# A change to a kernel

A Trainium2 kernel in raw Bass. Each change is traced through the code before it is run; then its result is given, and at the end why.

## The inputs

From the reference program:

~~~python
kernel_name = 'mk_prb_d1_jaxref_r4_a749c7'
~~~

The reference program's inputs, by name, type and shape:

~~~text
L0_attn_x: float32 [8, 512, 256]
L0_attn_Wq: float32 [256, 1024]
L0_attn_Wk: float32 [256, 1024]
L0_attn_Wv: float32 [256, 1024]
L0_attn_proj: float32 [64, 64]
L0_attn_Wo: float32 [1024, 256]
L0_attn_bo: float32 [256]
L0_ffn_g1: float32 [256]
L0_ffn_g2: float32 [256]
L0_ffn_wq: float32 [256, 256]
L0_ffn_wk: float32 [256, 64]
L0_ffn_wv: float32 [256, 64]
L0_ffn_wo: float32 [256, 256]
L0_ffn_gate: float32 [256, 4]
L0_ffn_w1: float32 [4, 256, 768]
L0_ffn_w2: float32 [4, 768, 256]
L0_ffn_w3: float32 [4, 256, 768]
~~~

## The kernel

This version passes the check below. Parts that the changes do not touch are left out, as marked.

~~~python
from contextlib import ExitStack
import concourse.bass as bass
from concourse import mybir
F32 = mybir.dt.float32
F32R = mybir.dt.float32r
BF16 = mybir.dt.bfloat16
ALU = mybir.AluOpType
ACT = mybir.ActivationFunctionType
AX = mybir.AxisListType.X
P = 128
B, S, D = 8, 512, 256
NJ = S // P
KT = D // P
# ... lines 14 to 16 left out
NH, NKV, HD = 16, 4, 16
NU = NH // 2
# ... lines 19 to 28 left out
NE, HID = 4, 768
NM = HID // P
NTOK = B * S
NN = NTOK // P
# ... lines 33 to 39 left out
class Steps:
    def __init__(self, sem, per):
        self.sem, self.per, self.b, self.k = sem, per, 0, 0
    def start(self, b):
        self.b, self.k = b, 0
    def link(self, eng, ins):
        self.k += 1
        assert self.k <= self.per, "more steps than counted"
        ins.then_inc(self.sem, 1)
        eng.wait_ge(self.sem, self.b * self.per + self.k)
    def end(self):
        assert self.k == self.per, (self.k, self.per)
def first(b):
    return isinstance(b, int) and b == 0
# ... lines 54 to 57 left out
def softmax_attention(nc, x, g1, wq, wk, wv, wo, ident_d, mask_d, cos_d, sin_d, qk_d, y2_d, y2_stored, ident, load_ahead, zero_ahead):
    x_v = x.rearrange("b (j p) d -> b p j d", p=P)
    y2_v = y2_d.rearrange("b (j p) d -> b p j d", p=P)
    qk_v = [d.rearrange("h (T p) t -> p T h t", p=P) for d in qk_d]
    with ExitStack() as ctx:
        def sb(name, shape, dt=F32):
            return ctx.enter_context(nc.sbuf_tensor(name, shape, dt))
        def sem(name):
            return ctx.enter_context(nc.semaphore(name))
        identb = sb("identb", [P, 2, P], BF16)
        maskb = sb("maskb", [P, 2, P], BF16)
        cos = sb("cos", [P, S])
        sin = sb("sin", [P, S])
        g1c = sb("g1c", [P, KT])
        WQ, WK, WV = 2 * D, 4 * 64, NKV * HD
# ... lines 73 to 78 stand in the diff
        vin = sb("vin", [P, 2, NJ])
        inv = sb("inv", [P, 2, NJ])
        vt = sb("vt", [P, NJ])
        sc = sb("sc", [P, NJ])
        mhalf = sb("mhalf", [P, 2 * NJ])
        xr = sb("xr", [P, NJ, D])
        xrT = [sb(f"xrT{i}", [P, KT, S], F32R) for i in range(2)]
        rc = sb("rc", [P, 3, S])
        rs = sb("rs", [P, 3, S])
        raw = rc[:, 0:KT, :]
        causal = sb("causal", [P, S])
        mask = causal[:, S - P:S]
        qk = sb("qk", [P, 2, 3, S], F32R)
        qs = [sb(f"qs{i}", [P, NU, S], F32R) for i in range(2)]
        kp = [sb(f"kp{i}", [P, 2, NKV, S], F32R) for i in range(2)]
        v32 = [sb(f"v32{i}", [P, NJ, NKV, 32]) for i in range(2)]
        vnew = sb("vnew", [P, NJ, NKV, HD])
        maxs = sb("maxs", [P, NJ, NH])
        negT = sb("negT", [NH, S], F32R)
        prob = sb("prob", [P, 2, 4, 1280])
        oT = sb("oT", [P, 2, S])
        rsum = sb("rsum", [P, NJ, 4])
        on2 = sb("on2", [P, NJ, D])
        o2T = [sb(f"o2T{i}", [P, KT, S], F32R) for i in range(2)]
        y2 = sb("y2", [P, NJ, D])
        ones = y2[0:1, 0:2, :].rearrange("p j d -> p (j d)").unsqueeze(1)
        ps = ctx.enter_context(nc.psum_tensor("ps", [P, 8, 512], F32))
        FRONT, MAXB, EXPB, PVB, TAILB = 0, 1, 4, 6, 7
# ... lines 107 to 116 stand in the diff
        roots_ready = sem("roots_ready")
        xr_ready = sem("xr_ready")
        ln_steps = Steps(sem("ln_step"), 7)
        front_psum = sem("front_psum")
        front_evac = sem("front_evac")
        front_hi = sem("front_hi")
        parts_ready = sem("parts_ready")
        parts_steps = Steps(sem("parts_step"), 6)
        parts_stored = sem("parts_stored")
        stacked = [sem(f"stacked{i}") for i in range(2)]
        shift_psum = sem("shift_psum")
        shift_evac = sem("shift_evac")
        v_ready = sem("v_ready")
        max_psum = sem("max_psum")
        max_evac = sem("max_evac")
# ... lines 132 to 138 stand in the diff
        ot_recip = sem("ot_recip")
        ot_evac = sem("ot_evac")
        tail_psum = sem("tail_psum")
        tail_hi = sem("tail_hi")
        tail_evac = sem("tail_evac")
        NF, NM_, NX, NT = 9, 6 * NU, 5 * NU, 4
        STACKS = 1 + 2 * 3 + 2 * 3
# ... lines 146 to 152 left out
        def order(f, m, e, t):
            E = [("exp", u, k) for u in range(NU) for k in range(5)] if e is not None else []
            out, ready = [], []
            rows_at = (9, 10) if e is not None else (6, 7)
            front_at = [rows_at[1] + 2 + (7 * n // 2 if e is not None else 3 * n) + k for n in range(NF) for k in range(2)]
            def quad(n, last=""):
                return [("pv" + last, n, k) for k in range(len(PV_PIECES))] + [("ot" + last, n, 0)]
            def exp():
                if E:
                    _, u, k = E.pop(0)
                    while k == 0 and u % 2 == 0 and any(n <= u // 2 - 2 for _, n, _ in ready):
                        out.append(ready.pop(0))
# ... lines 165 to 170 stand in the diff
                if m is not None:
                    out.append(("max", i // 6, i % 6))
                if t is not None and e is not None and i in LAST_QUAD_AT:
                    out.append(quad(NQ - 1, "_last")[LAST_QUAD_AT.index(i)])
                if m is not None and i == VALUES_AT:
                    out.append(("values", 0, 0))
                if t is not None and i in TAIL_AT:
                    out.append(("tail", *divmod(TAIL_AT.index(i), 2)))
                if f is not None and i in rows_at:
                    out.append(("rows", 0, rows_at.index(i)))
                if i >= (EXP_FROM if m is not None else 3):
                    exp()
                if f is not None and i in front_at:
                    out.append(("front", *divmod(front_at.index(i), 2)))
                elif ready:
                    out.append(ready.pop(0))
                if len(ready) > 3:
                    out.append(ready.pop(0))
            while E:
                exp()
                if ready:
                    out.append(ready.pop(0))
            out += ready
            if m is not None:
                out.append(("shift", 0, 0))
# ... lines 196 to 198 left out
        def quad_batch(what, e, t, par):
            return (t, par) if what.endswith("_last") else (e, 1 - par)
        def front_bank(e, n):
            return ps[:, FRONT if e is not None or n % 2 == 0 else EXPB, :]
        def exp_banks(m):
# ... lines 204 to 209 stand in the diff
                    sp.dma_start(kp[1 - par][r:r + 1, a, :, :].bitcast(F32), ones.broadcast_to([1, NKV, S])).then_inc(ones_loaded[1 - par], 16)
            if f is not None:
                for i, T in enumerate(T_ORDER):
                    sp.wait_ge(parts_ready, 3 * f + 1 + i)
                    sp.dma_start(qk_v[1 - par][:, T, :, :], qk[:, :, T, :].bitcast(F32)).then_inc(parts_stored, 16)
                    if i == 1:
                        load_stacks(sp, f, e, par, 0)
# ... lines 217 to 219 left out
            if m is not None:
                sp.wait_ge(shift_evac, m + 1)
                for a in range(2):
                    r = 64 * a + SHIFT_ROW
                    sp.dma_start(qs[par][r:r + 1, :, :].bitcast(F32),
                                 negT[NU * a:NU * a + NU, :].bitcast(F32)).then_inc(shift_loaded, 16)
            if f is not None:
                load_stacks(sp, f, e, par, 1)
        def load_stacks(sp, f, e, par, half):
            q, k = qs[1 - par][:].bitcast(F32), kp[1 - par][:].bitcast(F32)
            us, gs = slice(4 * half, 4 * half + 4), slice(2 * half, 2 * half + 2)
            if e is not None:
                sp.wait_ge(exp_psum, NX * e + NX // 2 * (half + 1))
            sp.dma_start(q[SHIFT_ROW:SHIFT_ROW + 65:64, us, :],
                         zrow[:].broadcast_to([2, NU // 2, S])).then_inc(stacked[half], 16)
            sp.wait_ge(parts_stored, 16 * (3 * f + 2 + half))
            for a in range(2):
                for r, h in PARTS_Q:
                    src = qk_d[1 - par][h, 0:NH * HD, :].rearrange("(u a c) t -> a c u t", a=2, c=HD)
                    sp.dma_start(q[64 * a + r:64 * a + r + HD, us, :], src[a][:, us, :]).then_inc(stacked[half], 16)
                for r, h in PARTS_K:
                    src = qk_d[1 - par][h, NH * HD:(NH + NKV) * HD, :].rearrange("(g c) t -> c g t", c=HD)
                    sp.dma_start(k[64 * a + r:64 * a + r + HD, a, gs, :], src[:, gs, :]).then_inc(stacked[half], 16)
        def pe_part(pe, f, m, e, t, par):
            for what, n, k in order(f, m, e, t):
                if what == "front":
                    bank = front_bank(e, n)
                    if k:
                        pass
                    elif n and e is None:
                        if n > 1:
                            pe.wait_ge(front_evac, NF * f + (KT if n == KT else n - 1))
                        if n == KT and first(f):
                            pe.wait_ge(weights_ready, 2)
                    elif n:
                        pe.wait_ge(front_evac, NF * f + n)
                    elif m is not None:
                        if not first(m):
                            pe.wait_ge(shift_evac, m)
                        pe.wait_ge(front_evac, NF * f)
                    if n < KT:
                        pe.wait_ge(xr_ready, NJ * f + NJ)
                        for j in (2 * k, 2 * k + 1):
                            last = nc.tensor.transpose(bank[:, j * P:(j + 1) * P], xr[:, j, n * P:(n + 1) * P], ident[:])
                    elif n < 8:
                        T, rot = T_ORDER[(n - 2) // 2], n % 2
                        c = T * P + rot * D if T < 2 else WQ + rot * P
                        w = [wA[i][:, k, c:c + P] for i in range(2)]
                        last = mm3(nc, bank, w[0], w[1], xrT[0][:, k, :], xrT[1][:, k, :], k == 0, k == KT - 1)
                    else:
                        for j in (2 * k, 2 * k + 1):
                            for kt in range(KT):
                                l = [xrT[i][:, kt, j * P:(j + 1) * P] for i in range(2)]
                                w = [wA[i][:, kt, WQ + WK:] for i in range(2)]
                                last = mm3(nc, bank[:, j * WV:(j + 1) * WV], l[0], l[1], w[0], w[1],
                                           kt == 0, kt == KT - 1)
                    if k:
                        last.then_inc(front_psum, 1)
                elif what == "max":
                    j, heads = MUNITS[k]
                    i = 6 * n + k
                    if i == 0 and isinstance(m, int) and m < 2:
                        pe.wait_ge(ones_loaded[par], 32)
                    if i % (6 * NU // 2) == 0:
                        pe.wait_ge(stacked[i // (6 * NU // 2)], 16 * STACKS * (m + 1))
                    if not (first(m) and i < 3):
                        pe.wait_ge(max_evac, NM_ * m + i - 2)
                    w, nh = (j + 1) * P, len(heads)
                    for x, a in enumerate(heads):
                        last = nc.tensor.matmul(ps[:, MAXB + i % 3, x * w:(x + 1) * w], qs[par][:, n, j * P:(j + 1) * P],
                                                kp[par][:, a, n // 2, 0:w], start=(x == 0), stop=(nh == 1))
                    if nh == 2:
                        diag = ps[:, MAXB + i % 3, 0:nh * w].rearrange("p (a k) -> p a k", k=w)[:, :, w - P:w]
                        last = nc.tensor.matmul(diag, identb[:, 0, :], maskb[:], start=False, stop=True)
                    last.then_inc(max_psum, 1)
                elif what == "shift":
                    pe.wait_ge(front_evac, NF * ((f if f is not None else B - 1) + 1))
                    if not first(m):
                        pe.wait_ge(shift_evac, m)
                    pe.wait_ge(max_evac, NM_ * (m + 1))
# ... lines 300 to 302 left out
                elif what == "exp":
# ... lines 304 to 310 left out
                    for a, kt in XUNITS[k]:
                        w = S - kt * P
                        nc.tensor.matmul(ps[:, banks[i % len(banks)], at:at + w], kp[1 - par][:, a, n // 2, kt * P:(kt + 1) * P],
                                         qs[1 - par][:, n, kt * P:], start=(at == 0), stop=False)
                        starts.append(at // P)
# ... lines 316 to 319 left out
                elif what in ("pv", "pv_last"):
                    b, vp = quad_batch(what, e, t, par)
# ... lines 322 to 327 left out
                    for i in PV_PIECES[k]:
                        w = S - i * P
                        for s in range(4):
                            last = nc.tensor.matmul(ps[32 * s:32 * s + 32, PVB, i * P:], v32[vp][:, i, n, :],
# ... lines 332 to 336 left out
                elif what in ("ot", "ot_last"):
                    b, _ = quad_batch(what, e, t, par)
# ... lines 339 to 361 left out
                                       wO[0][:, kt, :], wO[1][:, kt, :], kt == 0, kt == KT - 1)
                    if k:
                        last.then_inc(tail_psum, 1)
        def act_part(act, f, m, e, t, par):
            for what, n, k in order(f, m, e, t):
# ... lines 367 to 372 stand in the diff
                    q = n // 2
                    if n % 2 == 0 and k == 0 and not (first(e) and q < 2):
                        act.wait_ge(pv_done, NQ * e + q - 1)
                    s, banks = 2 * (n % 2), exp_banks(m)
# ... lines 377 to 383 left out
                    nc.scalar.activation(o, w, ACT.Exp, scale=HD ** -0.5).then_inc(exp_done, 1)
                elif what in ("pv", "pv_last") and k == len(PV_PIECES) - 1:
                    b, _ = quad_batch(what, e, t, par)
# ... lines 387 to 389 left out
                    nc.scalar.copy(oT[:, n % 2, :], ps[:, PVB, :]).then_inc(pv_evac, 1)
                elif what == "tail" and n < KT and k:
                    act.wait_ge(tail_psum, NT * t + n + 1)
                    nc.scalar.copy(o2T[0][:, n, :], ps[:, TAILB, :]).then_inc(tail_hi, 1)
        def dve_part(dve, f, m, e, t, par):
            for what, n, k in order(f, m, e, t):
# ... lines 396 to 402 stand in the diff
                    nc.vector.tensor_copy(v32[par][:, :, :, 0:HD], vnew[:]).then_inc(v_ready, 1)
                elif what == "stats" and k < 2:
                    if k == 0:
                        ln_steps.start(f)
                        dve.wait_ge(x_loaded, 16 * (f + 1))
                    for j in (2 * k, 2 * k + 1):
                        last = nc.vector.bn_stats(st[:, j, :], x_sb[:, j, :])
                    ln_steps.link(dve, last)
                    nc.vector.memset(sc[:, 0:1], 0.0)
                elif what == "stats":
                    for j in range(NJ - 1):
                        nc.vector.bn_aggr(mv[:, j, :], st[:, j, :])
                    ln_steps.link(dve, nc.vector.bn_aggr(mv[:, NJ - 1, :], st[:, NJ - 1, :]))
                    var = mv[:, :, 1:2].rearrange("p j o -> p (j o)")
                    ln_steps.link(dve, nc.vector.tensor_scalar(vin[:, 0, :], var, LN_EPS, None, ALU.add))
# ... lines 418 to 423 stand in the diff
                        ln_steps.link(dve, nc.vector.tensor_tensor(sc[:], inv[:, 0, :], inv[:, 1, :], ALU.mult))
                        ln_steps.end()
                    for j in (2 * k, 2 * k + 1):
# ... lines 427 to 433 stand in the diff
                        nc.vector.tensor_tensor(xrT[1][:, n, :], bank, xrT[0][:, n, :].bitcast(F32),
                                                ALU.subtract).then_inc(front_evac, 1)
                    elif n < 8:
                        T, rot = T_ORDER[(n - 2) // 2], n % 2
                        dve.wait_ge(front_psum, NF * f + n + 1)
# ... lines 439 to 442 left out
                    else:
                        dve.wait_ge(front_psum, NF * f + n + 1)
                        nc.vector.tensor_copy(vnew[:], bank[:, 0:NJ * WV].rearrange("p (j g c) -> p j g c", j=NJ, c=HD)
                                              ).then_inc(front_evac, 1)
                elif what == "max":
# ... lines 448 to 455 stand in the diff
                        last = nc.vector.tensor_reduce(maxs[:, j, n:n + NU + 1:NU], scores.rearrange("p (a k) -> p a k", k=w),
                                                       AX, ALU.max)
                    else:
                        c = heads[0] * NU + n
                        last = nc.vector.tensor_tensor_reduce(scores, scores, causal[:, S - w:S], 1.0, -3.0e38,
                                                              ALU.add, ALU.max, maxs[:, j, c:c + 1])
                    last.then_inc(max_evac, 1)
                elif what == "shift":
# ... lines 464 to 467 left out
                elif what in ("ot", "ot_last"):
                    b, _ = quad_batch(what, e, t, par)
                    dve.wait_ge(ot_psum, NQ * b + n + 1)
                    o = ps[:, TAILB, :].rearrange("p (j s c) -> p j s c", j=NJ, s=4)
                    nc.vector.reciprocal(rsum[:], o[:, :, :, HD]).then_inc(ot_recip, 1)
                    dve.wait_ge(ot_recip, NQ * b + n + 1)
                    nc.vector.tensor_tensor(on2[:, :, n * 64:(n + 1) * 64].rearrange("p j (s c) -> p j s c", s=4),
                                            o[:, :, :, 0:HD], rsum[:].unsqueeze(3).broadcast_to([P, NJ, 4, HD]),
                                            ALU.mult).then_inc(ot_evac, 1)
                elif what == "tail" and k:
# ... lines 478 to 481 left out
                    else:
                        dve.wait_ge(tail_psum, NT * t + n + 1)
                        if n == KT and not first(t):
                            dve.wait_ge(y2_stored, 16 * t)
                        j = 2 * (n - KT)
# ... lines 487 to 494 stand in the diff
            for c in range(2):
                nc.vector.tensor_copy(identb[:, c, :], ident[:])
                last = nc.vector.tensor_copy(maskb[:, c, :], mask)
            last.then_inc(weights_ready, 1)
            dve.wait_ge(weights_loaded, 16 * 4)
            for kt in range(KT):
                ins = nc.vector.tensor_scalar(raw[:, kt, 0:D + 2 * WV], raw[:, kt, 0:D + 2 * WV],
# ... lines 502 to 510 stand in the diff
                nc.vector.tensor_copy(hi[:, kt, 0:D], raw[:, kt, 0:D])
                nc.vector.tensor_copy(hi[:, kt, WQ + WK:], raw[:, kt, D + WV:D + 2 * WV])
                for src, at, n in ((qv, D, D), (kv, WQ + P, WV), (kv, WQ + P + WV, WV)):
                    dst = hi[:, kt, at:at + n].rearrange("p (h c) -> p h c", c=HD)
                    nc.vector.tensor_scalar(dst[:, :, 0:8], src[:, :, 8:16], -1.0, None, ALU.mult)
                    nc.vector.tensor_copy(dst[:, :, 8:16], src[:, :, 0:8])
# ... lines 517 to 522 stand in the diff
                kv = raw[:, kt, D:D + WV].rearrange("p (h c) -> p h c", c=HD)
                for src, at, n in ((raw[:, kt, 0:D], 0, D), (raw[:, kt, D:D + WV], WQ, WV),
                                   (raw[:, kt, D:D + WV], WQ + WV, WV), (raw[:, kt, D + WV:D + 2 * WV], WQ + WK, WV)):
                    nc.vector.tensor_tensor(lo[:, kt, at:at + n], src, h32[:, at:at + n], ALU.subtract)
                for src, at, n in ((qv, D, D), (kv, WQ + P, WV), (kv, WQ + P + WV, WV)):
                    dst = lo[:, kt, at:at + n].rearrange("p (h c) -> p h c", c=HD)
                    h = h32[:, at:at + n].rearrange("p (h c) -> p h c", c=HD)
                    nc.vector.scalar_tensor_tensor(out=dst[:, :, 0:8], in0=src[:, :, 8:16], scalar=-1.0, in1=h[:, :, 0:8],
                                                   op0=ALU.mult, op1=ALU.subtract)
                    nc.vector.tensor_tensor(dst[:, :, 8:16], src[:, :, 0:8], h[:, :, 8:16], ALU.subtract)
            nc.vector.tensor_tensor(wO[1][:], on2[:, 0:KT, :], wO[0][:].bitcast(F32), ALU.subtract).then_inc(weights_ready, 1)
# ... lines 534 to 555 stand in the diff
                if i == 0 and not first(f):
                    pool.wait_ge(parts_stored, 16 * 3 * f)
                parts_steps.link(pool, nc.gpsimd.tensor_tensor(qk[:, 0, T, :], rc[:, T, :], rs[:, T, :], ALU.add))
                parts_steps.link(pool, nc.gpsimd.tensor_tensor(rc[:, T, :], rc[:, T, :], rs[:, T, :], ALU.add))
                nc.gpsimd.tensor_tensor(qk[:, 1, T, :], rc[:, T, :], qk[:, 0, T, :].bitcast(F32),
                                        ALU.subtract).then_inc(parts_ready, 1)
            parts_steps.end()
        def program(eng, part):
# ... lines 564 to 567 left out
            for m in range(3, B - 1, 2):
                part(eng, m + 1, m, m - 1, m - 2, 1)
                part(eng, m + 2, m + 1, m, m - 1, 0)
            part(eng, None, B - 1, B - 2, B - 3, 1)
            part(eng, None, None, B - 1, B - 2, 0)
            part(eng, None, None, None, B - 1, 1)
        block = ctx.enter_context(nc.Block())
        @block.sync
        def _(sp):
# ... lines 577 to 579 left out
            sp.dma_start(raw[:, :, 0:D], wq.rearrange("(k p) n -> p k n", p=P)).then_inc(weights_loaded, 16)
            sp.dma_start(raw[:, :, D:D + WV], wk.rearrange("(k p) n -> p k n", p=P)).then_inc(weights_loaded, 16)
            sp.dma_start(raw[:, :, D + WV:D + 2 * WV], wv.rearrange("(k p) n -> p k n", p=P)).then_inc(weights_loaded, 16)
# ... lines 583 to 585 left out
            load_ahead(sp)
            program(sp, sync_part)
        @block.tensor
        def _(pe):
            pe.wait_ge(ident_loaded, 16 * 2)
# ... lines 591 to 601 stand in the diff
            zero_ahead()
            program(dve, dve_part)
def linear_attention(nc, x, wk, wv, wo, bo, sel_d, g2, gate, w1, w2, w3, route, y2_d, xf_d, w_d, out, ident, pblk, qs,
                     plan, ahead_loaded, y2_stored, z_stored, r1_stored, xf_stored, wh_stored, wl_stored):
    def tiles(ap):
        return ap.rearrange("b (j p) d -> b p j d", p=P)
    def rows(ap):
        return ap[0:NTOK, :].rearrange("(b j p) d -> b p j d", p=P, j=NJ)
    x_v, y2_v = tiles(x), tiles(y2_d)
    out_v, xf_v = rows(out), rows(xf_d)
    with ExitStack() as ctx:
        def sb(name, shape, dt=F32):
            return ctx.enter_context(nc.sbuf_tensor(name, shape, dt))
        def sem(name):
            return ctx.enter_context(nc.semaphore(name))
        bob = sb("bob", [P, D])
        mhalf = sb("mhalf2", [P, NJ])
        WQ, WK, WV = ([sb(f"{n}{i}", [P, KT, INNER], F32R) for i in range(2)] for n in ("WQ", "WK", "WV"))
# ... lines 620 to 628 left out
        xnT = [sb(f"xnT{i}", [P, KT, S], F32R) for i in range(2)]
        kf = sb("kf", [P, 2, INNER])
        va = sb("va", [P, 2, NP_, PW])
        rt = sb("rt", [P, 2 * KT * S])
# ... lines 633 to 649 left out
        qf = sb("qf", [P, NP_, S])
        rdT = sb("rdT", [P, S], F32R)
        NQR = 4
        kvf = qs[:, 0:2, :].rearrange("p a (q c) -> p (a q) c", c=P)
        rd, rh = qs[:, 3, :], qs[:, 2, :].bitcast(F32R)
        QS = [sb(f"QS{i}", [P, NP_, S], F32R) for i in range(2)]
        xfT = rt[:, 0:KT * S].rearrange("p (k t) -> p k t", k=KT)
        raw = rt[:, KT * S:KT * S + HID]
        rc = rt[:, KT * S:KT * S + R_IOTA]
# ... lines 659 to 670 left out
        sr, hi, lo = (piece(2 * NN).rearrange("p (n r) -> p n r", r=2) for _ in range(3))
# ... lines 672 to 704 left out
        zeros_ready = sem("zeros2_ready")
# ... lines 706 to 709 left out
        x_loaded = sem("x2_loaded")
# ... lines 711 to 714 left out
        ln_steps = Steps(sem("ln2_step"), 2)
# ... lines 716 to 749 left out
        n_steps = Steps(sem("norm3_step"), 3)
# ... lines 751 to 757 left out
        route_steps = Steps(sem("route_step"), 24)
# ... lines 759 to 768 left out
        plan_steps = Steps(sem("plan_step"), 3)
# ... lines 770 to 798 left out
        def out_bank(e, i):
            return YB if e < B - 1 else RING + i
        def pe_out(pe, e, j):
            if j == 0:
                pe.wait_ge(qs_lo, NP_ * (e + 1))
                pe.wait_ge(kw_lo, NKW * (e + 1))
                if e < B - 1:
                    pe.wait_ge(lg_ready, e + 2)
            elif j == 2 and e < B - 1:
# ... lines 808 to 821 left out
        def pe_part(pe, b, n):
            pe.wait_ge(ring_evac_dve, NRD * b + KT)
            for u in range(16):
                j, w, half = u // 4, (WK, WK, WV, WV)[u % 4], u % 2
                ring_free(pe, b, u)
                for kt in range(KT):
                    l = [xnT[i][:, kt, j * P:(j + 1) * P] for i in range(2)]
                    r = [w[i][:, kt, half * 512:(half + 1) * 512] for i in range(2)]
# ... lines 830 to 949 left out
        def pe_totals(pe):
            pe.wait_ge(tables_made, 2)
            pe.wait_ge(sel_ready, 1)
            pe.wait_ge(qs_ready, NP_ * (B - 1))
# ... lines 954 to 959 left out
        def pe_table(pe, c):
            if c == 0:
                pe.wait_ge(y_evac, 2 * (B - 1))
# ... lines 963 to 968 left out
        def act_turn(act, n):
            for kt in range(KT):
                act.wait_ge(ring_psum, NR * n + kt + 1)
                nc.scalar.copy(xnT[0][:, kt, :], ps[:, RING + kt, :]).then_inc(t_hi, 1)
        def act_high(act, e, p):
            act.wait_ge(qs_ready, NP_ * e + p + 1)
            nc.scalar.copy(QS[0][:, p, :], qs[:, p % NQR, :]).then_inc(qs_hi, 1)
        HIGH_BEFORE = ((), (), (0,), (1,), (2, 3, 4), (5,), (6, 7), ())
        def act_part(act, b, n):
            for j in range(NJ):
                if NJ * b + j >= 2:
                    act.wait_ge(kv_psum, NJ * b + j - 1)
                for h in range(2):
# ... lines 982 to 985 left out
                    nc.scalar.copy(va_heads[:, 8 * (j % 2) + 4 * h:8 * (j % 2) + 4 * h + 4, :, :],
# ... lines 987 to 993 left out
            if n is None:
# ... lines 995 to 997 left out
                nc.scalar.copy(TOT, ps[:, DB, 0:P]).then_inc(tot_ready, 1)
            act.wait_ge(kv_psum, NJ * (b + 1))
            for bank in range(3):
                m = min(3, NP_ - 3 * bank)
                for a in range(2):
                    r, c = slice(LD * a, LD * a + LD), LD * a
                    last = nc.scalar.copy(kvf[r, 3 * bank:3 * bank + m, c:c + LD],
# ... lines 1005 to 1007 left out
            for a in range(2):
                nc.scalar.copy(diagonal(KV[0], a), diagonal(kvt, a)).then_inc(kv_hi, 1)
            act_unit(act, 4 * b + 2)
            for i in range(NKW):
# ... lines 1012 to 1017 left out
                nc.scalar.copy(KW[0][:, 2 * i:2 * i + 2, :], ps[:, DB + i % 2, :].rearrange("p (a d) -> p a d", a=2)
                               ).then_inc(kw_hi, 1)
            act_unit(act, 4 * b + 3)
        def act_xf(act, b, kt):
# ... lines 1022 to 1024 left out
            nc.scalar.copy(xfT[:, kt, :], ps[:, YB, :]).then_inc(xt_evac, 1)
        def act_unit(act, k):
# ... lines 1027 to 1031 left out
            e, kind, half = k // 6, k % 6 // 2, k % 2
            if kind < 2:
                nc.scalar.activation(whi[:], raw, ACT.Copy, scale=g2c[:, half:half + 1])
                nc.scalar.activation(raw, raw, ACT.Copy, scale=g2c[:, half:half + 1]).then_inc(unit_hi, 1)
            else:
                nc.scalar.copy(whi[:], raw).then_inc(unit_hi, 1)
        def pool_unit(pool, k):
# ... lines 1039 to 1043 left out
            nc.gpsimd.tensor_tensor(wlo[:], raw, whi[:].bitcast(F32), ALU.subtract).then_inc(unit_lo, 1)
        def sync_raw(sp, k):
# ... lines 1046 to 1051 left out
            e, kind, half = k // 6, k % 6 // 2, k % 2
            src = w2[e, half * 3 * P:(half + 1) * 3 * P, :].rearrange("(m p) n -> p m n", p=P) if kind == 2 else \
                (w1, w3)[kind][e, half * P:(half + 1) * P, :]
            dst = raw.rearrange("p (m n) -> p m n", n=D) if kind == 2 else raw
            sp.dma_start(dst, src).then_inc(raw_loaded, 16)
        def sync_unit(sp, k):
            if k >= UNITS:
                return
            e, kind, half = k // 6, k % 6 // 2, k % 2
            for h, (t, ready, stored) in enumerate(((whi, unit_hi, wh_stored), (wlo, unit_lo, wl_stored))):
                sp.wait_ge(ready, k + 1)
                if kind == 2:
                    dst = w_d[e, :, W2_AT + (h * NM + 3 * half) * D:W2_AT + (h * NM + 3 * half + 3) * D]
                    sp.dma_start(dst, t[:].bitcast(F32)).then_inc(stored, 16)
                else:
                    at = (h * KT + half) * NC * 512
# ... lines 1068 to 1074 left out
        def act_rd(act, e):
            act.wait_ge(rd_ready, e + 1)
            nc.scalar.copy(rh, rd).then_inc(rd_hi, 1)
        wq_raw = qs[:].rearrange("p a n -> p (a n)").rearrange("p (k n) -> p k n", k=KT)
# ... lines 1079 to 1083 left out
        def dve_stats(dve, n):
            ln_steps.start(n)
            dve.wait_ge(x_loaded, 16 * (n + 1))
# ... lines 1087 to 1115 left out
        def dve_scale(dve, e, p):
# ... lines 1117 to 1119 left out
            nc.vector.tensor_tensor(qs[:, p % NQR, :], ps[:, DB + p % 2, :], qf[:, p, :], ALU.mult).then_inc(qs_ready, 1)
        SCALE_AFTER = ((), (), (), (0, 1, 2), (3,), (4, 5, 6), (7,), ())
        def dve_part(dve, b, n):
# ... lines 1123 to 1166 left out
            for bank in range(3):
                m = min(3, NP_ - 3 * bank)
                sums = ps[:, KVB + bank, 0:m * PW].rearrange("p (q c) -> p q c", c=PW)[:, :, LD:LD + 1]
                last = nc.vector.tensor_tensor(kss[:, 3 * bank:3 * bank + m, :], hm[:, 3 * bank:3 * bank + m, :],
                                               sums.broadcast_to([P, m, CT]), ALU.mult)
# ... lines 1172 to 1218 left out
        def dve_tables(dve):
# ... lines 1220 to 1227 left out
            nc.vector.tensor_copy(nv[:, :, :, 0], rc[:, R_ID:R_ID + NN].unsqueeze(2).broadcast_to([P, NN, 2])
                                  ).then_inc(tables_made, 1)
        def wide(ap):
            return ap.unsqueeze(2).broadcast_to([P, NN, NE])
        def dve_choose(dve):
            s = route_steps
            s.start(0)
            dve.wait_ge(lg_ready, B)
            dve.wait_ge(gate_psum, B)
# ... lines 1237 to 1243 left out
            for r in range(NE):
                if r:
                    last = nc.vector.tensor_tensor(over[:, :, 0:r, r], pr[:, :, r:r + 1].broadcast_to([P, NN, r]),
                                                   pr[:, :, 0:r], ALU.is_gt)
                if r < NE - 1:
                    k = NE - 1 - r
                    last = nc.vector.tensor_tensor(over[:, :, r + 1:NE, r], pr[:, :, r:r + 1].broadcast_to([P, NN, k]),
# ... lines 1251 to 1265 left out
        def dve_place(dve):
# ... lines 1267 to 1269 left out
            s.link(dve, nc.vector.tensor_tensor(full, counts.unsqueeze(2).broadcast_to([P, NE, NN]),
                                                rc[:, R_FULL:R_FULL + NN].unsqueeze(1).broadcast_to([P, NE, NN]), ALU.is_gt))
# ... lines 1272 to 1275 left out
            last = nc.vector.scalar_tensor_tensor(out=slot, in0=ts.unsqueeze(1).broadcast_to([P, NN, NE]), scalar=float(P),
# ... lines 1277 to 1283 left out
            s.link(dve, nc.vector.tensor_scalar(hi, sr, 0.5 - P / 2, 1.0 / P, ALU.add, ALU.mult))
            s.link(dve, nc.vector.tensor_scalar(hi, hi, MAGIC, None, ALU.add))
            s.link(dve, nc.vector.tensor_scalar(hi, hi, MAGIC, None, ALU.subtract))
            s.link(dve, nc.vector.scalar_tensor_tensor(out=lo, in0=hi, scalar=-float(P), in1=sr,
# ... lines 1288 to 1291 left out
        def dve_table(dve, c):
            i = c % 2
            if c == 0:
                dve.wait_ge(kv_psum, NJ * B)
# ... lines 1296 to 1299 left out
            nc.vector.tensor_tensor(eq, iota[:, 0:TILES].unsqueeze(1).broadcast_to([P, CH, TILES]),
                                    chunk(hi, c).unsqueeze(2).broadcast_to([P, CH, TILES]), ALU.is_equal).then_inc(eq_ready, 1)
            nc.vector.tensor_tensor(hot[i], iota.unsqueeze(1).broadcast_to([P, CH, P]),
                                    chunk(lo, c).unsqueeze(2).broadcast_to([P, CH, P]), ALU.is_equal).then_inc(tab_ready, 1)
            dve.wait_ge(eq_ready, c + 1)
            val = nv[:, c * CH // 2:(c + 1) * CH // 2, :, :].rearrange("p n r v -> p (n r) v")
            nc.vector.tensor_tensor(tab[i], eq.unsqueeze(2).broadcast_to([P, CH, 2, TILES]),
                                    val.unsqueeze(3).broadcast_to([P, CH, 2, TILES]), ALU.mult).then_inc(tab_ready, 1)
        def dve_plan(dve):
            s = plan_steps
            s.start(0)
            s.link(dve, nc.vector.tensor_tensor(before_t, iota[:, 0:TILES].unsqueeze(2).broadcast_to([P, TILES, 3]),
                                                ts[:, 1:NE].unsqueeze(1).broadcast_to([P, TILES, 3]), ALU.is_ge))
            s.link(dve, nc.vector.reduce_sum(ef, before_t, AX))
            dve.wait_ge(qs_lo, NP_ * B)
# ... lines 1315 to 1330 left out
        def dve_finish(dve, e):
# ... lines 1332 to 1338 left out
            for p in range(NP_ // 2, NP_):
                dve.wait_ge(qs_hi, NP_ * e + p + 1)
                nc.vector.tensor_tensor(QS[1][:, p, :], qs[:, p % NQR, :], QS[0][:, p, :].bitcast(F32),
# ... lines 1342 to 1348 left out
        def pool_rnorm(pool, b):
            pool.wait_ge(ms_ready, b + 1)
            nc.gpsimd.tensor_tensor(inv3[:], ms[:], mhalf[:], ALU.pow).then_inc(roots3_ready, 1)
            pool.wait_ge(roots3_ready, b + 1)
            pool.wait_ge(r1_stored, 16 * (b + 1))
            nc.gpsimd.tensor_tensor(r1[:], r1[:], inv3[:].unsqueeze(2).broadcast_to([P, NJ, D]), ALU.mult).then_inc(xf_ready, 1)
# ... lines 1355 to 1358 left out
        def pool_norm(pool, n):
            pool.wait_ge(stats_ready, n + 1)
            nc.gpsimd.tensor_tensor(inv[:], vin[:], mhalf[:], ALU.pow).then_inc(roots_ready, 1)
        def pool_bias(pool, b):
            pool.wait_ge(xb_loaded, 16 * (b + 1))
            nc.gpsimd.tensor_tensor(xb[:], xb[:], bob[:].unsqueeze(1).broadcast_to([P, NJ, D]),
                                    ALU.add).then_inc(xb_ready, 1)
        def pool_load(pool, n):
# ... lines 1367 to 1369 left out
            pool.dma_start(xn[:], x_v[n]).then_inc(x_loaded, 16)
# ... lines 1371 to 1388 left out
        def pool_low(pool, e, pairs):
            for p in pairs:
                pool.wait_ge(qs_hi, NP_ * e + p + 1)
                nc.gpsimd.tensor_tensor(QS[1][:, p, :], qs[:, p % NQR, :], QS[0][:, p, :].bitcast(F32),
# ... lines 1393 to 1404 left out
        def sync_part(sp, b, n):
# ... lines 1406 to 1418 left out
            sp.dma_start(xb[:], x_v[b]).then_inc(xb_loaded, 16)
# ... lines 1420 to 1423 left out
        def program(eng, part):
            for b in range(B - 1):
                part(eng, b, b + 1)
            part(eng, B - 1, None)
        block = ctx.enter_context(nc.Block())
        @block.sync
        def _(sp):
# ... lines 1431 to 1434 left out
            sp.wait_ge(y2_stored, 16 * B)
            sync_load(sp, 0)
            sp.dma_start(bob[:], bo.rearrange("(a d) -> a d", a=1).broadcast_to([P, D])).then_inc(bob_loaded, 16)
# ... lines 1438 to 1444 left out
        def _(pe):
# ... lines 1446 to 1469 left out
            pe.wait_ge(zeros_ready, 2)
            program(pe, pe_part)
            pe_finish(pe, B - 1)
        @block.scalar
        def _(act):
            for i, w in enumerate((WQ, WK)):
# ... lines 1476 to 1478 left out
                nc.scalar.copy(qf[:, 0:2, :], ps[:, 0:2, :]).then_inc(turned_copied, 1)
                if i:
                    act.wait_ge(wv_loaded, 16)
                    nc.scalar.copy(WV[0][:], va_k).then_inc(wv_hi_made, 1)
                act.wait_ge(folded, i + 1)
                for kt in range(KT):
                    nc.scalar.copy(w[0][:, kt, :].rearrange("p (b n) -> p b n", b=2),
# ... lines 1486 to 1488 left out
            nc.scalar.copy(WO[0][:], wo_raw).then_inc(wo_hi_made, 1)
            act.wait_ge(lo_made, 2)
            act.wait_ge(pool_lo_made, 1)
            act.wait_ge(zeros_ready, 2)
            act.wait_ge(gate_loaded, 16 * 2)
            program(act, act_part)
            act_finish(act, B - 1)
        @block.gpsimd
        def _(pool):
            nc.gpsimd.memset(mhalf[:], -0.5).then_inc(mhalf_ready, 1)
# ... lines 1499 to 1510 left out
            pool_low(pool, B - 1, range(NP_ // 2))
            pool_z(pool, B - 1)
        @block.vector
        def _(dve):
# ... lines 1515 to 1530 left out
            nc.vector.memset(hm[:], 0.0).then_inc(zeros_ready, 1)
            dve.wait_ge(zeros_ready, 1)
# ... lines 1533 to 1535 left out
            last.then_inc(zeros_ready, 1)
            dve.wait_ge(zeros_ready, 2)
# ... lines 1538 to 1560 left out
            dve_finish(dve, B - 1)
def experts(nc, ident, xf_d, w_d, out, plan, z_stored, r1_stored, xf_stored, wh_stored, wl_stored):
    idx, wts, eoff, need = plan
    with ExitStack() as ctx:
        def sb(name, shape, dt=F32):
            return ctx.enter_context(nc.sbuf_tensor(name, shape, dt))
        def sem(name):
            return ctx.enter_context(nc.semaphore(name))
# ... lines 1569 to 1574 left out
        NX, NY = 4, 3
# ... lines 1576 to 1687 left out
        def act_x(act, i):
# ... lines 1689 to 1691 left out
            nc.scalar.copy(xT[0][i % 2][:], ps[:, XB, 0:D].rearrange("p (k t) -> p k t", k=KT)).then_inc(x_hi, 1)
        def act_tiles(act):
            act_x(act, 0)
            for s in range(NS + 2):
# ... lines 1696 to 1701 left out
                if 1 <= s <= NS:
# ... lines 1703 to 1706 left out
                    nc.scalar.copy(hT[0][k % NHR][:], ps[:, TB + k % 2, 0:2 * P]).then_inc(h_hi, 1)
# ... lines 1708 to 1753 left out
        def _(pool):
            nc.gpsimd.memset(xt[NX - 1], 0.0).then_inc(pad_zero, 1)
            pool.wait_ge(xf_stored, 16 * B)
            pool.wait_ge(pad_stored, 16 * 2)
            pool.wait_ge(z_stored, 16 * B)
            pool.wait_ge(r1_stored, 16 * B)
# ... lines 1760 to 1772 left out
def build(nc, t, out):
    qk_d = [nc.dram_tensor(f"qk_scratch{i}", (2, 3 * P, S), F32).ap() for i in range(2)]
    y2_d = nc.dram_tensor("y2_scratch", (B, S, D), F32).ap()
    xf_d = nc.dram_tensor("xf_scratch", (NTOK + P, D), F32).ap()
    w_d = nc.dram_tensor("w_scratch", (NE, P, W2_AT + 2 * NM * D), F32).ap()
    with ExitStack() as ctx:
        ident, pblk, qs = (ctx.enter_context(nc.sbuf_tensor(name, shape, F32))
                           for name, shape in (("ident", [P, P]), ("pblk", [P, P]), ("qs", [P, 4, S])))
        plan = [qs[:, 0, i * 72:i * 72 + TILES].bitcast(dt) for i, dt in
                enumerate((mybir.dt.uint32, F32, mybir.dt.int32, mybir.dt.int32))]
        pblk_zero, ahead_loaded, y2_stored, z_stored, r1_stored, xf_stored, wh_stored, wl_stored = (
            ctx.enter_context(nc.semaphore(name)) for name in ("pblk_zero", "ahead_loaded", "y2_stored", "z_stored", "r1_stored",
                                                               "xf_stored", "wh_stored", "wl_stored"))
        def load_ahead(sp):
            sp.dma_start(qs[:].rearrange("p a n -> p (a n)").rearrange("p (k n) -> p k n", k=KT),
# ... lines 1788 to 1796 left out
        linear_attention(nc, t['L0_attn_x'], t['L0_attn_Wk'], t['L0_attn_Wv'], t['L0_attn_Wo'], t['L0_attn_bo'], t['sel'],
                         t['L0_ffn_g2'], t['L0_ffn_gate'], t['L0_ffn_w1'], t['L0_ffn_w2'], t['L0_ffn_w3'], t['route'],
                         y2_d, xf_d, w_d, out, ident, pblk, qs, plan, ahead_loaded,
                         y2_stored, z_stored, r1_stored, xf_stored, wh_stored, wl_stored)
        experts(nc, ident, xf_d, w_d, out, plan, z_stored, r1_stored, xf_stored, wh_stored, wl_stored)
def constants():
# ... lines 1803 to 1810 left out
    inv_freq = (np.float32(1.0) / np.float32(10000.0) ** (np.arange(0, HD, 2, dtype=np.float32) / np.float32(HD)))
    angle = (np.arange(S, dtype=np.float32)[:, None] * inv_freq.astype(np.float32)[None, :]).astype(np.float32)
    angle = np.tile(np.concatenate([angle, angle], axis=-1).T, (P // HD, 1))
# ... lines 1814 to 1831 left out
def kernel(**inputs):
# ... lines 1833 to 1843 left out
    return r.results[0]["out"][:NTOK].reshape(B, S, D)
~~~

## The check

Each version is built for the chip and then run in the instruction-level simulator with its race detector on. The run must end, and the outputs must be finite and agree with the reference within bounds. A version can fail by a data race, a semaphore race, a deadlock, NaN or inf, wrong values, a read of memory that it has not written, or a refusal by the build. The simulator fills memory that was never written with NaN and refuses most reads of bytes that still belong to an earlier tile.

## Change 1, to the kernel above

~~~diff
--- before.py
+++ after.py
@@ -73,6 +73,7 @@
         wA = [sb(f"wA{i}", [P, KT, WQ + WK + WV], F32R) for i in range(2)]
         wO = [sb(f"wO{i}", [P, KT, D], F32R) for i in range(2)]
         zrow = sb("zrow", [2, 1, S])
+        zcol = sb("zcol", [P, 1])
         x_sb = sb("x_sb", [P, NJ, D])
         st = sb("st", [P, NJ, 6])
         mv = sb("mv", [P, NJ, 2])
@@ -107,10 +108,11 @@
         ident_loaded = sem("ident_loaded")
         consts_loaded = sem("consts_loaded")
         weights_loaded = sem("weights_loaded")
-        pool_prep = Steps(sem("pool_prep_step"), 2)
+        pool_prep = Steps(sem("pool_prep_step"), 1)
         dve_prep = Steps(sem("dve_prep_step"), 2)
         weights_ready = sem("weights_ready")
         zeros_ready = sem("zeros_ready")
+        pool_ready = sem("pool_ready")
         ones_loaded = [sem(f"ones_loaded{i}") for i in range(2)]
         x_loaded = sem("x_loaded")
         stats_ready = sem("stats_ready")
@@ -132,7 +134,6 @@
         shift_loaded = sem("shift_loaded")
         exp_psum = sem("exp_psum")
         exp_done = sem("exp_done")
-        causal_zero = sem("causal_zero")
         pv_done = sem("pv_done")
         pv_evac = sem("pv_evac")
         ot_psum = sem("ot_psum")
@@ -165,6 +166,12 @@
                     out.append(("exp", u, k))
                     if k == 2 and u and u % 2 == 0:
                         ready.extend(quad(u // 2 - 1))
+            if first(m):
+                out.append(("values", 0, 0))
+                out += [("stats", 0, k) for k in range(3)] + [("rows", 0, k) for k in range(2)]
+                out += [("front", n, k) for n in range(NF) for k in range(2)]
+                out += [("max", i // 6, i % 6) for i in range(NM_)]
+                return out + [("shift", 0, 0)]
             for i in range(NM_):
                 if f is not None and i in STATS_AT:
                     out.append(("stats", 0, STATS_AT.index(i)))
@@ -204,6 +211,7 @@
             return (EXPB, EXPB + 1) if m is not None else (EXPB, EXPB + 1, MAXB, MAXB + 1, MAXB + 2)
         def sync_part(sp, f, m, e, t, par):
             if f is not None and e is None:
+                sp.wait_ge(pool_ready, 2)
                 sp.wait_ge(zeros_ready, 2 - par)
                 for a in range(2):
                     r = 64 * a + SHIFT_ROW
@@ -367,6 +375,8 @@
                 if what == "front" and n < KT and k:
                     act.wait_ge(front_psum, NF * f + n + 1)
                     nc.scalar.copy(xrT[0][:, n, :], front_bank(e, n)).then_inc(front_hi, 1)
+                    if first(f) and n == KT - 1:
+                        zero_stacks(1)
                 elif what == "exp":
                     i = 5 * n + k
                     act.wait_ge(exp_psum, NX * e + i + 1)
@@ -396,7 +406,7 @@
                 bank = front_bank(e, n)
                 if what == "values":
                     if first(m):
-                        dve.wait_ge(zeros_ready, 1)
+                        dve.wait_ge(pool_ready, 2)
                     if not (isinstance(m, int) and m < 2):
                         dve.wait_ge(pv_done, NQ * (m - 1))
                     dve.wait_ge(front_evac, NF * (m + 1))
@@ -418,6 +428,8 @@
                     ln_steps.link(dve, nc.vector.reciprocal(vt[:], vin[:, 0, :]))
                     ln_steps.link(dve, nc.vector.tensor_tensor(vt[:], vt[:], var, ALU.mult))
                     nc.vector.tensor_scalar(vin[:, 1, :], vt[:], RMS_EPS, None, ALU.add).then_inc(stats_ready, 1)
+                    if first(f):
+                        prepare_weights(dve)
                 elif what == "rows":
                     if k == 0:
                         dve.wait_ge(roots_ready, f + 1)
@@ -427,7 +439,7 @@
                         nc.vector.tensor_scalar(xr[:, j, :], x_sb[:, j, :], mv[:, j, 0:1], sc[:, j:j + 1],
                                                 ALU.subtract, ALU.mult).then_inc(xr_ready, 1)
                     if first(f) and k:
-                        prepare_weights(dve)
+                        split_weights()
                 elif what == "front" and k:
                     if n < KT:
                         dve.wait_ge(front_hi, KT * f + n + 1)
@@ -448,8 +460,6 @@
                     j, heads = MUNITS[k]
                     i = 6 * n + k
                     dve.wait_ge(max_psum, NM_ * m + i + 1)
-                    if first(m) and i == 0:
-                        dve.wait_ge(causal_zero, 1)
                     w = (j + 1) * P
                     scores = ps[:, MAXB + i % 3, 0:w * len(heads)]
                     if len(heads) == 2:
@@ -487,8 +497,8 @@
                         nc.vector.tensor_copy(y2[:, j:j + 2, :],
                                               ps[:, TAILB, :].rearrange("p (j d) -> p j d", j=2)).then_inc(tail_evac, 1)
         def zero_stacks(i):
-            nc.gpsimd.memset(qs[i][:].bitcast(F32), 0.0)
-            nc.gpsimd.memset(kp[i][:].bitcast(F32), 0.0).then_inc(zeros_ready, 1)
+            nc.scalar.copy(qs[i][:].rearrange("p u t -> p (u t)"), zcol[:].broadcast_to([P, NU * S]))
+            nc.scalar.copy(kp[i][:].rearrange("p a g t -> p (a g t)"), zcol[:].broadcast_to([P, 2 * NKV * S])).then_inc(zeros_ready, 1)
         def prepare_weights(dve):
             dve.wait_ge(ident_loaded, 16 * 2)
             dve.wait_ge(consts_loaded, 16 * 3)
@@ -502,9 +512,6 @@
                                               g1c[:, kt:kt + 1], None, ALU.mult)
             dve_prep.link(dve, ins)
             hi, lo = wA
-            q = raw[:, :, 0:D]
-            def halves(ap):
-                return ap.rearrange("p k (h c) -> p k h c", c=HD)
             for kt in range(KT):
                 qv = raw[:, kt, 0:D].rearrange("p (h c) -> p h c", c=HD)
                 kv = raw[:, kt, D:D + WV].rearrange("p (h c) -> p h c", c=HD)
@@ -517,6 +524,8 @@
                 for at in (WQ, WQ + WV):
                     nc.vector.tensor_copy(hi[:, kt, at:at + WV], raw[:, kt, D:D + WV])
             dve_prep.link(dve, nc.vector.tensor_copy(wO[0][:], on2[:, 0:KT, :]))
+        def split_weights():
+            hi, lo = wA
             for kt in range(KT):
                 h32 = hi[:, kt, :].bitcast(F32)
                 qv = raw[:, kt, 0:D].rearrange("p (h c) -> p h c", c=HD)
@@ -534,22 +543,12 @@
         def pool_part(pool, f, m, e, t, par):
             if f is None:
                 return
-            if not first(f):
-                pool.wait_ge(xr_ready, NJ * f)
-                pool.dma_start(x_sb[:], x_v[f]).then_inc(x_loaded, 16)
             pool.wait_ge(stats_ready, f + 1)
             nc.gpsimd.tensor_tensor(inv[:].rearrange("p a j -> p (a j)"), vin[:].rearrange("p a j -> p (a j)"),
                                     mhalf[:], ALU.pow).then_inc(roots_ready, 1)
-            if first(f):
-                nc.gpsimd.memset(causal[:, 0:S - P], 0.0).then_inc(causal_zero, 1)
-                nc.gpsimd.memset(ones, 1.0)
-                for i in range(2):
-                    nc.gpsimd.memset(v32[i][:], 0.0)
-                pool_prep.link(pool, nc.gpsimd.memset(zrow[:], 0.0))
-                for i in range(2):
-                    nc.gpsimd.memset(v32[i][:, :, :, HD:HD + 1], 1.0)
-                zero_stacks(0)
-                zero_stacks(1)
+            if f < B - 1:
+                pool.wait_ge(xr_ready, NJ * f + NJ)
+                pool.dma_start(x_sb[:], x_v[f + 1]).then_inc(x_loaded, 16)
             parts_steps.start(f)
             for i, T in enumerate(T_ORDER):
                 pool.wait_ge(front_evac, NF * f + 2 * i + 4)
@@ -591,11 +590,21 @@
             program(pe, pe_part)
         @block.scalar
         def _(act):
+            act.wait_ge(pool_ready, 1)
+            zero_stacks(0)
             program(act, act_part)
         @block.gpsimd
         def _(pool):
-            pool_prep.link(pool, nc.gpsimd.memset(mhalf[:], -0.5))
             pool.dma_start(x_sb[:], x_v[0]).then_inc(x_loaded, 16)
+            nc.gpsimd.memset(zcol[:], 0.0).then_inc(pool_ready, 1)
+            nc.gpsimd.memset(mhalf[:], -0.5)
+            for i in range(2):
+                nc.gpsimd.memset(v32[i][:], 0.0)
+            pool_prep.link(pool, nc.gpsimd.memset(causal[:, 0:S - P], 0.0))
+            for i in range(2):
+                nc.gpsimd.memset(v32[i][:, :, :, HD:HD + 1], 1.0)
+            nc.gpsimd.memset(ones, 1.0)
+            nc.gpsimd.memset(zrow[:], 0.0).then_inc(pool_ready, 1)
             program(pool, pool_part)
         @block.vector
         def _(dve):
~~~

### Trace

1. The hunks, in order.
   - `zcol` [P,1] is added.
   - `pool_prep` drops to one step. `pool_ready` arrives and `causal_zero` goes.
   - `order` gains a `first(m)` branch: values, stats, rows, front, max, shift.
   - `sync_part` also waits `pool_ready` 2 before the `ones` DMA.
   - ACT runs `zero_stacks(1)` after its front copy n=1 of batch 0.
   - DVE "values" waits `pool_ready` 2 instead of `zeros_ready` 1.
   - `prepare_weights` moves to the end of stats. `split_weights` takes its second half, after rows.
   - The `causal_zero` wait in max is removed.
   - `zero_stacks` becomes two ScalarE copies of `zcol`.
   - The x load of f+1 moves to after the pow of f. The Pool memsets move ahead of `program`.

2. Is there space for `zcol`? Bytes per partition:
   - identb+maskb 1024, cos+sin 4096, wA 13312, wO 4096, zrow 2048, x_sb 4096: 28672.
   - xr 4096, xrT 8192, rc+rs 12288, causal 2048, qk 12288: 67584.
   - qs 32768, kp 32768, v32 4096, vnew 1024, maxs 256, negT 2048, prob 40960: 181504.
   - oT, on2, y2 4096 each and o2T 8192: 201984.
   - st 96, mv, vin, inv and mhalf 32 each, vt, sc 16 each, rsum 64, g1c 8: about 330.
   - Outer ident, pblk 1024 and qs 8192: about 211,530 in all.

   The Trainium skill's SBUF page gives about 208 KiB usable. `zcol` adds 4 bytes, or a few tens if padded, against a margin of about 1,200. It fits. The semaphore count is unchanged: one added, one removed.

3. Pool prologue. The x DMA is issued, then `memset(zcol).then_inc(pool_ready, 1)`, mhalf, v32 zeros, and causal through `pool_prep.link`. That is k=1 against per=1, so the assertion holds and Pool waits for 1. The v32 ones column follows its zeros behind that wait, as does `ones`, and zrow raises `pool_ready` to 2. The pow reads mhalf, written before the waited causal memset on the same partitions and so the same cores. Partition 0 of y2 holds `ones`, and zrow's completion joins all eight cores. Value 2 therefore covers causal, v32, ones and zrow.

4. ACT zeroing. ACT waits `pool_ready` 1, which only zcol's memset supplies. `qs[i]` flattens to [128,4096], as 8·512, and `kp[i]` to 2·4·512 = 4096. The input is a step-0 read of an SBUF column and the output is F32R, as in the existing `nc.scalar.copy(xrT[0]...)`. ScalarE may write SBUF, and 4096 is under its 64K free limit. The increment sits on the second copy. ScalarE's queue is strict FIFO, so the qs copy precedes it.

5. Can a DMA reach `qs[1]`/`kp[1]` before their zeros? For f=4 the code gives par 1, so even f fills stack 0 and f=1 has par 0. Sync then waits `zeros_ready` 2 - 0 = 2 before writing `kp[1]`, and every `load_stacks` for f=1 comes later on that sequencer. For f=0 it waits for 1, stack 0. ACT raises 1 before `program` and 2 after front n=1, k=1 of f=0. That copy depends only on `front_psum`, hence on xr, and PE does not wait on zeros for f=0 fronts. No circle forms. PE's first max waits `ones_loaded` and `stacked`, both raised by DMAs behind sync's zero waits.

6. Weight preparation on DVE. After stats k=2 of f=0, `stats_ready` is signalled before `prepare_weights` begins, so Pool can compute roots meanwhile. Preparation waits ident 32, consts 48 and weights 64, all DMA counts. The scaling link and the `wO[0]` link make the two counted `dve_prep` steps. The second link waits out the hi writes. `split_weights` then reads hi, raw, on2 and wO[0], binds its own `hi, lo`, and each kt binds qv, kv and h32. The removed `q` and `halves` have no printed use. `weights_ready` gets 1 from maskb and 2 from `wO[1]`, and PE waits for 2 at n=KT. raw aliases rc, and DVE's front n≥2 writes come after split in its stream, needing PE products that themselves needed weights_ready 2.

7. Does the new `first(m)` order deadlock? Here m=0, f=1, e=t=None. DVE values waits `pool_ready` 2 and `front_evac` 9, both supplied in the f=0 part. Stats of f=1 waits `x_loaded` 32. Pool issues that load in f=0 after `xr_ready` 4, which DVE's f=0 rows give. Rows of f=1 wait `roots_ready` 2, and Pool's pow needs only `stats_ready` 2, coming before its `xr_ready` 8 wait. PE front n=0 waits `front_evac` 9; n=1 follows; n=2 waits 9+2; n=8 waits 9+7. DVE evacuates each in the same sequence. PE's max then waits `stacked`, whose two halves for batch 0 are loaded in sync's f=0 part. Sync's `shift_evac` 1 wait in the f=1 part follows its f=1 stores and, of the stack loads, precedes only half 1 of batch 1, not needed by max of batch 0. All wait edges point backwards.

8. Buffers under the reordering. values reads vnew before the f=1 front n=8 overwrites it, with DVE's `ln_steps` waits of the f=1 stats between the two, having waited for the completed evacuation. xr of f=0 was transposed before DVE's f=0 front evacuations, so rows of f=1 are safe. PSUM: fronts alternate banks 0 and 4 and max uses 1 to 3; n=0 waits for all nine f=0 evacuations, so n=1 finds bank 4 drained. Max i<3 has no evacuation wait, but banks 1 to 3 are unused until then. Shift waits `front_evac` 18, and f=2's front waits `shift_evac` 1. DVE's rc waits for f≥1 are left out and unaltered by the hunks.

9. The removed `causal_zero`: does max still see zeroed columns? DVE emits values first in that branch, waiting `pool_ready` 2, and Pool itself waited on the causal memset before zrow. `dve.wait_ge(pool_ready, 2)` covers it. The constant DMA writes only the other slice, used as `mask`.

10. The x_sb prefetch. For f=1 the wait is `xr_ready` 8, for f=6 it is 28, and f=7 loads nothing. Each value means all four row operations have finished, and bn_stats ran earlier on DVE. Loads total 8, so x_loaded tops out at 128, the final demand. Only one load is in flight at a time, so no count is filled by another DMA.

11. Weighing. No printed access lacks an order and no wait lacks its increments. The riskiest new access is ScalarE's late zeroing of stack 1, closed by `sp.wait_ge(zeros_ready, 2 - par)`; second is DVE's causal read, closed through values. The residual risk lies in unseen lines. The forecast is a pass.

Verdict before the run: it passes the check (chance of passing: 86 in 100).

### Result

The version failed with a semaphore race.

~~~text
SemaphoreRace: SP (I-111) increments semaphore 129:stacked0 from 208 to 224 and is not ordered after PE (I-562)'s wait for it >= 208, which can be met by SP (I-73) (incremented it to 16), SP (I-75) (incremented it to 32), SP (I-76) (incremented it to 48), SP (I-77) (incremented it to 64), SP (I-78) (incremented it to 80), SP (I-79) (incremented it to 96), SP (I-80) (incremented it to 112), SP (I-81) (incremented it to 128), SP (I-82) (incremented it to 144), SP (I-83) (incremented it to 160), SP (I-84) (incremented it to 176), SP (I-85) (incremented it to 192), SP (I-86) (incremented it to 208) and also by SP (I-75) (incremented it to 32), SP (I-76) (incremented it to 48), SP (I-77) (incremented it to 64), SP (I-78) (incremented it to 80), SP (I-79) (incremented it to 96), SP (I-80) (incremented it to 112), SP (I-81) (incremented it to 128), SP (I-82) (incremented it to 144), SP (I-83) (
~~~

## Trying a fix

PE (I-562) is the m=0 max wait: `16 * STACKS * (m + 1)` is 16·13=208. SP I-73 and I-75 to I-86 are batch 0's thirteen half-0 DMAs; I-111, raising 208 to 224, is batch 1's `zrow` DMA. The second list is cut. With e=None, `load_stacks` has no `exp_psum` wait. Sync reaches I-111 after `parts_ready` 5, reached through batch 1's fronts. The `first(m)` line emitting all `front` before `max` lets those fronts precede PE's wait; earlier they were interleaved with max. `parts_stored` counts the stores, not the batch-0 stack DMAs. I-111 must follow either the wait or the counted increments. A `stacked[half]` wait in `load_stacks` supplies the latter, keeps the new order and guards both halves; half 1 already follows `shift_evac`.

~~~diff
--- before.py
+++ after.py
@@ -237,4 +237,6 @@
             q, k = qs[1 - par][:].bitcast(F32), kp[1 - par][:].bitcast(F32)
             us, gs = slice(4 * half, 4 * half + 4), slice(2 * half, 2 * half + 2)
+            if not first(f):
+                sp.wait_ge(stacked[half], 16 * STACKS * f)
             if e is not None:
                 sp.wait_ge(exp_psum, NX * e + NX // 2 * (half + 1))
~~~

Before batch 1 adds to `stacked[0]`, sync now waits for 208, so I-111 follows every increment PE counts. Later batches wait for 16·13·f likewise. Those increments come from DMAs sync issued already, so the wait needs no later work and closes no circle. It takes no space and no semaphore. The other counters reordered by `first(m)` have one ordered producer in the printed lines. What remains is a second fault hidden behind this one, perhaps in left-out lines; a pass is likely. Chance of passing: 87 in 100.

The patched version passed the check.

The run confirms that the added wait removes the reported race; the patched version was not run on a chip. It is a cure. With `e` set, `exp_psum` already gives the order, so a wait under `e is None` would do. That narrower wait was not run, and the increments of `exp_psum` and `shift_evac` and the first calls in `program` stand in left-out lines. The forecast's "one ordered producer" is false for `ones_loaded`: two unordered DMAs raise it, safely, since nothing adds to it later.

## Why change 1 failed

The rule, for a wait for at least a count: an increment that the wait did not count is safe if it is ordered after that wait, or after the increments that the wait counted. Otherwise it may stand in for one of them. Before the change the first leg held: max i=0 was emitted at the start of the loop and the fronts began at i = 9, so the chain through the fronts put SP behind PE's wait. Pool's second increment of `pool_ready` is safe by the other leg: both come from Pool in program order.

On the hazard in general, the Trainium skill's DMA page says a second DMA's early completions can fill the first's count. In the failing version no printed line makes SP wait on `stacked[0]` itself before it issues batch 1's half-0 stack DMAs. The failing version was not run on a chip.

The trace in hindsight. Step 7 missed the race. Its slip that `pool_ready` 2 is supplied in the f=0 part, when Pool raises it before `program`, decides nothing. It noted that SP's `shift_evac` 1 wait "precedes only half 1 of batch 1, not needed by max of batch 0", and that max waits `stacked`, but looked only for deadlock. "All wait edges point backwards" does not show that later increments of the same semaphore are held back. Half 0 of batch 1 was never checked against PE's `stacked` wait, although `load_stacks(sp, f, e, par, 0)`, the new order of `("front", n, k)` and `("max", i // 6, i % 6)`, and the shared `.then_inc(stacked[half], 16)` were all printed and showed the race before the run.

Step 10 asked the right question, whether another DMA could fill a count, but only of `x_loaded`. Step 11's "No printed access lacks an order" weighed accesses and left out increments that a wait does not count, so its forecast of a pass was wrong. Its riskiest access, the zeroing of stack 1, is not what the message reports.

To carry over. When a change reorders one engine's stream, check each wait for at least a count that moves later and each increment that can now come earlier: every increment that the wait does not count and that may stand in for one that it counts must be ordered after the wait, or after the increments that it counts, and that order may have come only from the old instruction sequence.
